# A change to a kernel

A Trainium2 kernel in raw Bass. Each change is traced through the code before it is run; then its result is given, and at the end why.

## The inputs

From the reference program:

~~~python
kernel_name = 'mk_sandwich_d2_jaxref_r8_98d689'
~~~

The reference program's inputs, by name, type and shape:

~~~text
L0_attn_batch: float32 [16, 512, 128]
L0_attn_W_qkv: float32 [128, 384]
L0_attn_u_qkv: float32 [384]
L0_attn_sigma_qkv: float32 [1]
L0_attn_W_proj: float32 [128, 128]
L0_attn_u_proj: float32 [128]
L0_attn_sigma_proj: float32 [1]
L0_ffn_W_gate: float32 [128, 8]
L0_ffn_W1: float32 [8, 128, 512]
L0_ffn_b1: float32 [8, 512]
L0_ffn_W2: float32 [8, 512, 128]
L0_ffn_b2: float32 [8, 128]
L1_attn_Wq: float32 [128, 128]
L1_attn_bq: float32 [128]
L1_attn_Wk: float32 [128, 128]
L1_attn_bk: float32 [128]
L1_attn_Wv: float32 [128, 128]
L1_attn_bv: float32 [128]
L1_attn_Wo: float32 [128, 128]
L1_attn_bo: float32 [128]
L1_attn_pos_emb: float32 [1, 8, 125]
L1_ffn_Win: float32 [128, 64]
L1_ffn_bin_: float32 [64]
L1_ffn_W1: float32 [64, 16]
L1_ffn_b1: float32 [64, 16]
L1_ffn_W2: float32 [64, 16]
L1_ffn_b2: float32 [64]
L1_ffn_Wout: float32 [64, 128]
L1_ffn_bout: float32 [128]
~~~

## The kernel

This version passes the check below. Parts that the changes do not touch are left out, as marked.

~~~python
import concourse.bass as bass
from concourse import mybir
from contextlib import ExitStack
F32 = mybir.dt.float32
BF16 = mybir.dt.bfloat16
ALU = mybir.AluOpType
ACT = mybir.ActivationFunctionType
AX = mybir.AxisListType
P = 128
S, N, D = 16, 512, 128
C = N // P
T = S * C
# ... lines 13 to 25 left out
class Ticks:
    def __init__(self, sem, base=0):
        self.sem, self.base, self.n = sem, base, 0
# ... lines 29 to 33 left out
def await_(eng, passed, sem, value):
    eng.wait_ge(sem, value)
    eng.sem_inc(passed, 1)
def load_and_prepare(nc, a, t, sem):
# ... lines 38 to 42 left out
    def row(v, n):
        return v.rearrange("(o n) -> o n", o=1).broadcast_to([P, n])
    with ExitStack() as ctx:
        def sb(name, shape, dt=F32):
            return ctx.enter_context(nc.sbuf_tensor(name, shape, dt))
# ... lines 48 to 87 left out
        with nc.Block() as block:
# ... lines 89 to 99 left out
            def _(pool):
# ... lines 101 to 108 left out
                last = t.causal[:, N - P:N]
# ... lines 110 to 211 left out
R = S // C
G = 4
XE = 4
GROUPS = C * R
# ... lines 216 to 222 left out
GATES_IN_ROW = {2: 0, 3: 1, 5: 2, 7: 3, 9: 4, 11: 5, 13: 6}
HIGH_AFTER = {(2, 3): 0, (4, 3): 1, (6, 3): 2, (8, 3): 3, (10, 3): 4, (12, 3): 5, (14, 3): 6}
def experts(nc, a, t, sem, sb, bank):
# ... lines 226 to 237 left out
    m.s_total, m.s_y1, m.s_x1 = sem("experts_summed"), sem("experts_normalised"), sem("experts_added")
    m.passed = {k: sem("passed2_" + k) for k in ("vector", "scalar", "pool", "sync")}
    passed = m.passed
    m.xn1, m.xn1_t, m.xn1_t2 = sb("xn1", [P, G, D]), sb("xn1_t", [P, N]), sb("xn1_t2", [P, N])
    m.xe, m.hidden, m.total = sb("xe", [P, XE, N]), sb("hidden", [P, 4, N]), sb("total", [P, G, D])
# ... lines 243 to 313 left out
    def a_rows(act, j):
        await_(act, passed["scalar"], m.s_rstd_p, j + 1)
        for n in range(G):
            ins = act.activation(m.xn1[:, n, :], tile(j, n), ACT.Identity, scale=rstd_p[:, n:n + 1], bias=shift_p[:, n:n + 1])
        ins.then_inc(m.s_xnp, 1)
    def pe_turn_rows(pe, j, bank, s_fill):
        pe.wait_ge(m.s_xnp, j + 1)
        for n in range(G):
            mm = pe.transpose(bank[:, n * P:(n + 1) * P], m.xn1[:, n, :], t.ident[:, :])
# ... lines 323 to 327 left out
    def v_gates(dve, j, bank, s_fill, fill, s_read):
        dve.wait_ge(s_fill, fill)
        dve.tensor_copy(gate[:, :, :], bank[:, 0:G * E].rearrange("p (g e) -> p g e", e=E)).then_inc(s_read, 1)
        await_(dve, passed["vector"], s_read, fill + 1)
        for n in range(G):
            own(dve.max(top[:, n, :], gate[:, n, :]))
        dve.wait_ge(m.s_vec, own.value())
        dve.tensor_tensor(shifted[:, :, :], gate[:, :, :], top[:, :, 0:1].broadcast_to([P, G, E]), ALU.subtract)\
           .then_inc(m.s_gated, 1)
        own(dve.tensor_tensor(keep[:, :, :], gate[:, :, :], top[:, :, 1:2].broadcast_to([P, G, E]), ALU.is_ge))
        dve.wait_ge(m.s_vec, own.value())
    def a_gate_exp(act, j):
        await_(act, passed["scalar"], m.s_gated, j + 1)
        act.activation(gexp[:, :, :], shifted[:, :, :], ACT.Exp).then_inc(m.s_gexp, 1)
# ... lines 342 to 358 left out
    def a_mask(act, bank, s_fill, fill, s_read):
        await_(act, passed["scalar"], s_fill, fill)
        act.activation(m.mask_t[:, :], bank[0:E, :], ACT.Copy).then_inc(s_read, 1)
    mask_from = mask_scratch.rearrange("(o e) n -> o e n", o=1).broadcast_to([P, E, N])
# ... lines 363 to 378 left out
    def a_expert_rows(act, j):
        if j > 0:
            await_(act, passed["scalar"], m.s_xe, E * j)
        act.activation(m.xn1_t[:, :], m.xn1_t2[:, :], ACT.Copy, bias=1.0).then_inc(m.s_xt, 1)
# ... lines 383 to 419 left out
    def a_total(act, j, bank):
        if j > 0:
            await_(act, passed["scalar"], m.s_x1, j)
        await_(act, passed["scalar"], m.s_y, E * F * (j + 1))
        act.activation(m.total[:, :, :], bank[:, :].rearrange("p (g d) -> p g d", g=G), ACT.Copy).then_inc(m.s_total, 1)
    def v_sum_stats(dve, j):
# ... lines 426 to 428 left out
        for n in range(G):
            own(dve.bn_stats(stats_e[:, n, :], m.total[:, n, :]))
# ... lines 431 to 434 left out
    def a_sum_scale(act, j):
        await_(act, passed["scalar"], m.s_total, j + 1)
        await_(act, passed["scalar"], m.s_rstd_e, j + 1)
        for n in range(G):
            ins = act.activation(m.total[:, n, :], m.total[:, n, :], ACT.Identity, scale=rstd_e[:, n:n + 1], bias=shift_e[:, n:n + 1])
        ins.then_inc(m.s_y1, 1)
    def v_sum_add(dve, j):
        dve.wait_ge(m.s_y1, j + 1)
        dve.tensor_tensor(block(j), block(j), m.total[:, :, :], ALU.add).then_inc(m.s_x1, 1)
# ... lines 444 to 446 left out
    m.pe_gates, m.v_gates, m.a_gate_exp, m.v_mask, m.pe_mask, m.a_mask = pe_gates, v_gates, a_gate_exp, v_mask, pe_mask, a_mask
# ... lines 448 to 460 left out
def item_at(b, w, s):
    quad = QUADS * b + w - FIRST_ITEM_QUAD
    return len(ITEM_UNITS) * quad + ITEM_UNITS.index(s) if quad >= 0 and s in ITEM_UNITS else None
def causal_attention(nc, a, t, m, sem):
    scratch = {k: nc.dram_tensor("stack_" + k, [H, PARTS, HD, N], BF16, kind="Internal").ap() for k in "qk"}
# ... lines 466 to 482 left out
    passed = {k: sem("passed_" + k) for k in ("tensor", "vector", "scalar", "pool", "sync")}
    row_fills = ["max1", "turn3", "rows_turned", "gates", "out0", "out1", "max2", "turn0", "mask",
                 "in0", "in1", "max3", "turn1", "in2", "max0", "turn2"]
    before_fills = ["row0_in0", "row0_in1", "row0_in2", "in0", "in1", "in2", "max0"]
    def fills_of(b):
# ... lines 488 to 490 left out
        if b not in GATES_IN_ROW:
            absent |= {"rows_turned", "gates", "mask"}
# ... lines 493 to 500 left out
    def fill_no(b, name):
        return before_fills.index(name) if b < 0 else first_fill[b] + fills_of(b).index(name)
    with ExitStack() as ctx:
        def sb(name, shape, dt=F32):
            return ctx.enter_context(nc.sbuf_tensor(name, shape, dt))
# ... lines 506 to 509 left out
        h_bank = ctx.enter_context(nc.psum_tensor("hidden_bank", [P, 512], F32))
# ... lines 511 to 515 left out
        outs, attn = sb("outs", [P, N]), sb("attn", [P, NQ, D])
        attn_t, rden = sb("attn_t", [P, N]), sb("rden", [P, NQ, 4])
        rest, xn = attn_t, attn_t[:, :].rearrange("p (c d) -> p c d", d=D)
        xn_t, y = sb("xn_t", [P, N]), m.xn1
        stats, mv, rstd = sb("stats", [P, NQ, 6]), sb("mv", [P, NQ, 2]), sb("rstd", [P, NQ])
        stats2, mv2, rstd2 = sb("stats2", [P, NQ, 6]), sb("mv2", [P, NQ, 2]), sb("rstd2", [P, NQ])
        parts = {k: sb("parts_" + k, [P, MR, N], BF16) for k in "qk"}
# ... lines 523 to 543 left out
        def pe_scores_turned(pe, b, par, w, s):
# ... lines 545 to 547 left out
            for n, (kt, p, at) in enumerate(PIECES[s]):
                u, width = 2 * w + p, N - kt * P
                for e in range(2):
                    if n == 0 and e == 0:
                        pe.wait_ge(s_exp, 20 * b + 5 * w + s + 1)
                    mm = pe.matmul(st_bank[:, e, at:at + width], t.k_stack[64 * e:64 * e + KS + MR, par, u, kt * P:(kt + 1) * P],
                                   t.q_stack[64 * e:64 * e + KS + MR, par, u, kt * P:N], start=True, stop=True)
            mm.then_inc(s_st, 1)
        def pe_values(pe, b, par, w, kt):
# ... lines 557 to 561 left out
            for g in range(4):
                mm = pe.matmul(o_bank[32 * g:32 * g + 32, kt * P:N], t.v_ext[:, par, kt, 4 * w + g, :],
                               probs[:, g, KEYS_AT[kt]:KEYS_AT[kt] + N - kt * P], start=(kt == 0), stop=(kt == VALUES_ORDER[-1]),
# ... lines 565 to 596 left out
        def pe_row(pe, b, par, first=False, late=False, last=False):
            late, gates = late or last, GATES_IN_ROW.get(b)
            for w in range(QUADS):
                for s in range(UNITS):
                    pe_scores_turned(pe, b, par, w, s)
                    if not (last and w >= 2):
# ... lines 603 to 613 left out
                    if w == 0 and s == 1 and not last:
                        pe_project_values(pe, fill_no(b, "max1"))
                    if w == 0 and s == 2 and not last:
# ... lines 617 to 619 left out
                    if s == 2 and w == 3 and not last:
                        pe_turn_max(pe, b + 1, 0, fill_no(b, "max0"))
                    if s == 3 and w > 0:
                        pe_turn_outputs(pe, b, w - 1, fill_no(b, f"turn{w - 1}"))
                    if s == 3 and w == 0 and not first:
                        pe_turn_outputs(pe, b - 1, 3, fill_no(b, "turn3"))
                    if w == 2 and s in (0, 1) and not late:
                        pe_project_in(pe, b + 2, s, fill_no(b, f"in{s}"))
                    if w == 3 and s == 0 and not late:
                        pe_project_in(pe, b + 2, 2, fill_no(b, "in2"))
                    if gates is not None and w == 0 and s == 4:
                        pe_fill_wait(pe, fill_no(b, "rows_turned"))
# ... lines 632 to 635 left out
                    if gates is not None and w == 1 and s == 4:
                        pe_fill_wait(pe, fill_no(b, "mask"))
# ... lines 638 to 649 left out
        def v_maxima(dve, b, w, s):
# ... lines 651 to 653 left out
            for kt, p, at in PIECES[s]:
                qt = NQ - 1 - kt
                width = (qt + 1) * P
                for e in range(2):
                    scores = s_bank[:, e, at:at + width]
                    ins = dve.tensor_tensor_reduce(scores, scores, t.causal[:, N - width:N], 1.0, LOWEST, ALU.add, ALU.max,
# ... lines 660 to 704 left out
        def v_row(dve, b, own, first=False, late=False, last=False):
            late, gates = late or last, GATES_IN_ROW.get(b)
            for w in range(QUADS):
                for s in range(UNITS):
                    if not (last and w >= 2):
                        v_maxima(dve, *later(b, w), s)
                    if s == 3 and (w > 0 or not first):
                        v_norm_outputs(dve, own, (w - 1) % QUADS, fill_no(b, f"turn{(w - 1) % QUADS}"))
                    if first and w == 1 and s == 1:
                        dve.wait_ge(t.rest_x_loaded, 16 * (S - 2))
                    if w == 1 and s == 1 and not late:
# ... lines 716 to 718 left out
                    if w == 1 and s == 4 and not late:
# ... lines 720 to 722 left out
                    if w == 2 and s == 1 and not late:
                        v_first_part(dve, own, b + 2, "q", fill_no(b, "in1"))
                    if w == 3 and s == 0 and not late:
# ... lines 726 to 732 left out
                    if gates is not None and w == 1 and s == 0:
                        m.v_gates(dve, gates, misc, s_misc, fill_no(b, "gates") + 1, s_misc_read)
# ... lines 735 to 741 left out
        def a_copy_max(act, b, w, fill):
# ... lines 743 to 745 left out
            act.activation(mrows[:, w % 2, :], turned_max, ACT.Copy).then_inc(s_misc_read, 1)
        def a_exp(act, b, w, s):
# ... lines 748 to 751 left out
            if s < 4:
                at = KEYS_AT[first_kt]
                dst, src = probs[:, 2 * p:2 * p + 2, at:at + N], st_bank[:, :, :]
# ... lines 755 to 759 left out
        def a_copy_outputs(act, b, w, turned=None):
# ... lines 761 to 763 left out
            act.activation(outs[:, :], o_bank[:, :], ACT.Copy).then_inc(s_o_copied, 1)
        def a_copy_misc(act, dst, fill):
            await_(act, passed["scalar"], s_misc, fill + 1)
            act.activation(dst, misc[:, :], ACT.Copy).then_inc(s_misc_read, 1)
        def a_place_values(act, b, par):
# ... lines 769 to 771 left out
            act.activation(t.v_ext[:, par, :, :, 0:HD], misc[:, :].rearrange("p (c h d) -> p c h d", c=NQ, d=HD), ACT.Copy)\
# ... lines 773 to 777 left out
        def turned_before(b, w, first):
            if w >= 2:
                return fill_no(b, f"turn{w - 2}")
# ... lines 781 to 783 left out
        def a_row(act, b, par, first=False, late=False, last=False):
            late, gates = late or last, GATES_IN_ROW.get(b)
            for w in range(QUADS):
                for s in range(UNITS):
# ... lines 788 to 796 left out
                    if w == 0 and s == 1 and not last:
# ... lines 798 to 800 left out
                    if s == 2 and w == 3 and not last:
                        a_copy_max(act, b + 1, 0, fill_no(b, "max0"))
                    if w == 2 and s == 0 and not late:
# ... lines 804 to 806 left out
                    if gates is not None and w == 0 and s == 4:
                        a_copy_misc(act, m.xn1_t2[:, :], fill_no(b, "rows_turned"))
                    if gates is not None and w == 1 and s == 1:
                        m.a_gate_exp(act, gates)
                    if gates is not None and w == 1 and s == 4:
                        m.a_mask(act, misc, s_misc, fill_no(b, "mask") + 1, s_misc_read)
# ... lines 813 to 848 left out
        def p_rstd(pool, m, r, which, b):
            await_(pool, passed["pool"], s_var[which], b + 1)
            pool.tensor_scalar(r[:, :], m[:, :, 1], EPS, None, ALU.add).then_inc(s_shifted[which], 1)
            await_(pool, passed["pool"], s_shifted[which], b + 1)
            pool.tensor_tensor(r[:, :], r[:, :], t.minus_half[:, :], ALU.pow).then_inc(s_rstd[which], 1)
# ... lines 854 to 858 left out
        def p_row(pool, b, first=False, late=False, last=False):
            late, gates = late or last, GATES_IN_ROW.get(b)
            for w in range(QUADS):
                for s in range(UNITS):
# ... lines 863 to 865 left out
                    if s == 1 and w == 3 and not last:
                        p_split_maxima(pool, b + 1, 0, fill_no(b, "max3"))
                    if w == 1 and s == 2 and not late:
                        p_rstd(pool, mv, rstd, "in", b + 2)
                    if w == 1 and s == 3 and not first:
                        p_rstd(pool, mv2, rstd2, "out", b - 1)
                    if w == 2 and s == 2 and not late:
                        p_parts(pool, b + 2, "q", fill_no(b, "in1"))
                    if w == 3 and s == 1 and not late:
# ... lines 875 to 903 left out
        def d_row(sp, b, par, first=False, late=False, last=False):
            late = late or last
            if not last:
                d_load(sp, b + 1, 1 - par)
            for w in range(1, QUADS):
                d_max_rows(sp, par, w, fill_no(b, f"max{w}"))
                if w == 2 and b in GATES_IN_ROW:
                    m.d_mask_low(sp, GATES_IN_ROW[b], s_misc_read, fill_no(b, "mask") + 2)
                if (b, w) in HIGH_AFTER:
                    m.d_mask_high(sp, HIGH_AFTER[b, w])
            if not late:
                await_(sp, passed["sync"], s_stack, 64 * b + 128)
                d_write(sp, b + 2, "q")
            if not last:
# ... lines 918 to 920 left out
            if not late:
# ... lines 922 to 929 left out
        def all_rows(eng, row):
            for b in range(S):
                row(eng, b, b % 2, first=(b == 0), late=(b == S - 2), last=(b == S - 1))
        with nc.Block() as block:
# ... lines 934 to 957 left out
            def _(dve):
# ... lines 959 to 972 left out
                for b in range(S):
                    v_row(dve, b, own, first=(b == 0), late=(b == S - 2), last=(b == S - 1))
# ... lines 975 to 993 left out
            def _(pool):
                m.p_means(pool)
                p_rstd(pool, mv, rstd, "in", 0)
                p_parts(pool, 0, "q", fill_no(-1, "row0_in1"))
                p_parts(pool, 0, "k", fill_no(-1, "row0_in2"))
                p_rstd(pool, mv, rstd, "in", 1)
# ... lines 1000 to 1002 left out
                for b in range(S):
                    p_row(pool, b, first=(b == 0), late=(b == S - 2), last=(b == S - 1))
                m.p_weighted_rows(pool, EARLY_ITEMS // F + 1)
                m.p_weighted_rows(pool, EARLY_ITEMS // F + 2)
                p_rstd(pool, mv2, rstd2, "out", S - 1)
# ... lines 1008 to 1015 left out
                d_write(sp, 1, "k")
                d_max_rows(sp, 0, 0, fill_no(-1, "max0"))
                all_rows(sp, d_row)
SUMMED_BY = 4
# ... lines 1020 to 1050 stand in the diff
    steps = [Step(item, 0, keys=0, gates=7), Step(item, 16, summed=6, keys=1, gates=8),
             Step(item + 16, 16, keys=2)]
    gates = {0: 9, 1: 10, 3: 11, 4: 12, 5: 13, 7: 14, 8: 15}
# ... lines 1054 to 1060 stand in the diff
    steps[-1].last_stages = {MIDDLE: GROUPS - 1}
    return steps
def experts_and_mixing(nc, a, t, m, sem, out):
    x_out = out.rearrange("s (c p) d -> p c s d", p=P)
    steps = all_steps()
    s_vec_k = sem("vector_step_keys")
    s_vec_m, s_vec_q = sem("vector_step_weights"), sem("vector_step_values")
    s_var1, s_shift1, s_rstd1, s_xn1 = sem("variances1"), sem("shifted1"), sem("inverse_dev1"), sem("rows_normalised1")
    s_var2, s_shift2, s_rstd2, s_xn2 = sem("variances2"), sem("shifted2"), sem("inverse_dev2"), sem("rows_normalised2")
    s_m1, s_m1_read = sem("bank_m1_filled"), sem("bank_m1_read")
# ... lines 1071 to 1074 left out
    s_k, s_k_read = sem("kinks_product"), sem("kinks_read")
# ... lines 1076 to 1078 left out
    s_vprod, s_vsum = sem("weighted_values"), sem("weighted_values_summed")
    s_wsum, s_wsum_read = sem("weights_summed"), sem("weight_sums_read")
    s_q, s_q_read = sem("queries_product"), sem("queries_copied")
    s_mixed, s_x2 = sem("mixture_copied"), sem("x_after_last")
    s_out = sem("rows_written")
    passed = {k: sem("passed1_" + k) for k in ("vector", "scalar", "pool", "sync")}
# ... lines 1085 to 1091 stand in the diff
    with ExitStack() as ctx:
        def sb(name, shape, dt=F32):
            return ctx.enter_context(nc.sbuf_tensor(name, shape, dt))
        banks = [ctx.enter_context(nc.psum_tensor(f"rest_bank{i}", [P, 512], F32)) for i in range(7)]
        h_bank, m1, k_bank, mix_bank, m2, w_bank = banks[0:2], banks[2], banks[3], banks[4], banks[5], banks[6]
        inner_bank, outer_bank, z_bank = h_bank[0], h_bank[1], m.y_bank
        y_bank = m.y_bank
        stats1, mv1, rstd1, shift1 = sb("stats1", [P, G, 6]), sb("mv1", [P, G, 2]), sb("rstd1", [P, G]), sb("shift1", [P, G])
        stats2, mv2, rstd2, shift2 = sb("stats2b", [P, G, 6]), sb("mv2b", [P, G, 2]), sb("rstd2b", [P, G]), sb("shift2", [P, G])
        kv = sb("kv", [P, 2 * S, 2 * D])
        kept = sb("kept", [P, R, N])
        q = sb("q", [P, G, D])
        kinks = sb("kinks", [P, 2 * NPOS, G, H])
        prod = sb("prod", [P, S, D])
# ... lines 1106 to 1120 stand in the diff
        kterms += [prod[:, :, :].rearrange("p t c -> p (t c)")[:, n * S * G * H:(n + 1) * S * G * H] for n in range(2)]
        z_t = rows_t
        def tiles(g):
            return t.x[:, G * g:G * g + G, :]
# ... lines 1125 to 1131 stand in the diff
        def pe_fill_wait(pe, name, group):
            pe.wait_ge(s_m1_read, fill_of[name, group])
        def pe_turn_keys(pe, g):
            pe_fill_wait(pe, "turn", g)
            pe.wait_ge(s_xn1, g + 1)
            for j in range(G):
                mm = pe.transpose(m1[:, j * P:(j + 1) * P], m.xn1[:, j, :], t.ident[:, :])
            mm.then_inc(s_m1, 1)
        def pe_keys_values(pe, g, half):
            pe_fill_wait(pe, ("low", "high")[half], g)
            for j in range(2):
                n = 2 * half + j
                mm = pe.matmul(m1[:, j * 2 * D:(j + 1) * 2 * D], kept[:, g % R, n * P:(n + 1) * P], t.w_at[:, D:3 * D],
                               start=True, stop=True)
            mm.then_inc(s_m1, 1)
        def pe_queries(pe, i):
            if i > 1:
                pe.wait_ge(s_wsum_read, i - 1)
            for j in range(G):
                mm = pe.matmul(w_bank[:, j * P:(j + 1) * P], kept[:, i % R, j * P:(j + 1) * P], t.w_at[:, 0:D], start=True, stop=True)
            mm.then_inc(s_q, 1)
        def pe_kinks(pe, i, j):
            pe.wait_ge(s_k_read, 4 * i + j + 1)
            pe.matmul(k_bank[:, :], kept[:, i % R, j * P:(j + 1) * P], t.w_kink[:, :], start=True, stop=True).then_inc(s_k, 1)
        def pe_weight_sums(pe, i):
            pe.wait_ge(s_p, i)
            pe.wait_ge(s_q_read, min(i + 1, GROUPS))
# ... lines 1159 to 1163 left out
        def pe_mix(pe, i, j):
            if j == 0 and i > 1:
                pe.wait_ge(s_mixed, i - 1)
            pe.wait_ge(s_vprod, 4 * (i - 1) + j + 1)
            for k in range(S):
                mm = pe.matmul(mix_bank[:, j * P:(j + 1) * P], weighted(i)[j][:, k, :], t.ident[:, :],
                               start=(k == 0), stop=(k == S - 1), is_transpose=True)
            mm.then_inc(s_vsum, 1)
        def pe_project(pe, i):
# ... lines 1173 to 1177 left out
            for j in range(G):
                mm = pe.matmul(m2[:, j * P:(j + 1) * P], o_t[:, j * P:(j + 1) * P], t.w_o[:, :],
                               start=False, stop=(j == G - 1), skip_group_check=True)
            mm.then_inc(s_m2, 1)
        def pe_turn_last(pe, g):
            pe.wait_ge(s_xn2, g + 1)
            if g == 0:
                pe.wait_ge(m.s_relu, E * F * GROUPS)
# ... lines 1186 to 1190 left out
        def pe_inner(pe, g):
            pe.wait_ge(s_turned2_read, g + 1)
            pe.matmul(inner_bank[:, :], t.w_in[:, :], rows_t[:, :], start=True, stop=True).then_inc(s_in, 1)
# ... lines 1194 to 1199 left out
        def pe_turn_result(pe, g):
            pe.wait_ge(s_z, g + 1)
            if g == 0:
                pe.wait_ge(m.s_total, GROUPS)
# ... lines 1204 to 1213 left out
            if 2 <= k < 2 + K2:
                pe_outer(pe, g, k - 2)
            if k == 2 + K2:
                pe_turn_result(pe, g)
        def pe_step(pe, step):
# ... lines 1219 to 1250 stand in the diff
                hidden_item, product_item = step.hidden_at(k), step.product_at(k)
                if hidden_item is not None:
                    m.pe_hidden(pe, hidden_item, h_bank[hidden_item % 2], hidden_item - 1)
                if product_item is not None:
                    m.pe_expert(pe, product_item, y_bank)
# ... lines 1256 to 1264 left out
        def v_keys_stats(dve, g):
            v_stats(dve, own_k, row(g), stats1, mv1, s_var1, s_rstd1, g)
        def v_logits(dve, own, i, j):
            if j == 0:
                dve.wait_ge(s_q_read, i + 1)
            keys = keys_of(i)[:, :, 0:D]
            own(dve.tensor_tensor(prod[:, :, :], q[:, j, :].unsqueeze(1).broadcast_to([P, S, D]), keys, ALU.mult))
            dve.wait_ge(s_vec_m, own.value())
            ins = dve.tensor_reduce(logits[:, :, j, :], prod[:, :, :].rearrange("p t (h d) -> p t h d", d=HD),
                                    AX.X, ALU.add)
            if j == G - 1:
                ins.then_inc(s_lg, 1)
                dve.wait_ge(s_lg, i + 1)
            else:
                own(ins)
                dve.wait_ge(s_vec_m, own.value())
        def v_positions(dve, own, i):
            dve.wait_ge(s_tanh, 2 * i + 2)
            blocks = pos[:, :, :, :].rearrange("p (b k) g h -> p b k (g h)", k=CUM)
            for k in range(CUM - 2, -1, -1):
                own(dve.tensor_tensor(blocks[:, :, k, :], blocks[:, :, k, :], blocks[:, :, k + 1, :], ALU.add))
                dve.wait_ge(s_vec_m, own.value())
            for b in range(S // CUM - 2, -1, -1):
                own(dve.tensor_tensor(blocks[:, b, :, :], blocks[:, b, :, :],
                                      blocks[:, b + 1, 0, :].unsqueeze(1).broadcast_to([P, CUM, G * H]), ALU.add))
                dve.wait_ge(s_vec_m, own.value())
            dve.wait_ge(s_k_read, 4 * i + 5)
            own(dve.scalar_tensor_tensor(acc[:, :, :, :].rearrange("p t g h -> p (t g h)"),
                                         logits[:, :, :, :].rearrange("p t g h -> p (t g h)"), SCALE,
                                         kinks[:, NPOS:, :, :].rearrange("p t g h -> p (t g h)"), ALU.mult, ALU.add))
            dve.wait_ge(s_vec_m, own.value())
# ... lines 1296 to 1309 left out
        def v_softmax(dve, own, i):
            by_key = lambda x: x[:, :, :, :].rearrange("p t g h -> p (g h) t")
            flat = lambda x: x[:, :, :, :].rearrange("p t g h -> p t (g h)")
            dve.wait_ge(s_vec_m, own.value())
            own(dve.tensor_reduce(peak[:, :], by_key(acc), AX.X, ALU.max))
# ... lines 1315 to 1323 left out
            dve.wait_ge(s_vec_q, own.value())
            flat = acc[:, :, :, :].rearrange("p t g h -> p t (g h)")
            own(dve.tensor_tensor(flat, flat, wsum[:, :].unsqueeze(1).broadcast_to([P, S, G * H]), ALU.mult))
            dve.wait_ge(s_vec_q, own.value())
# ... lines 1328 to 1337 stand in the diff
            v_stats(dve, own, rows, stats2, mv2, s_var2, s_rstd2, 2 * (i - 1) + number)
        def v_mixed_stats(dve, own, i):
            dve.wait_ge(s_m2, i)
            v_stats2(dve, own, i, 1, lambda j: m2[:, j * P:(j + 1) * P])
        def v_mixed_add(dve, own, i):
            g = i - 1
            dve.wait_ge(s_m2_read, i)
            own(dve.tensor_tensor(tiles(g), tiles(g), y2[:, :, :], ALU.add))
            await_(dve, passed["vector"], s_vec_q, own.value())
            v_stats2(dve, own, i, 2, row(g))
        def v_last_stats(dve, own, g):
            dve.wait_ge(s_z_turned, g + 1)
            v_stats(dve, own, lambda j: z_bank[:, j * P:(j + 1) * P], stats3, mv3, s_var3, s_rstd3, g)
        def v_last_add(dve, g):
            dve.wait_ge(s_y3, g + 1)
            dve.tensor_tensor(tiles(g), tiles(g), y3[g % 2][:, :, :], ALU.add).then_inc(s_x2, 1)
        def v_step(dve, step, before):
# ... lines 1355 to 1362 stand in the diff
                m.v_sum_add(dve, step.summed)
            if keys is not None:
                if keys % R > 0:
                    dve.wait_ge(m.s_x1, group_of(keys) + 1)
                v_keys_stats(dve, keys)
            if step.summed is not None and not sum_first:
                m.v_sum_stats(dve, step.summed)
            if BACK in stages_before:
                v_last_stats(dve, own_q, stages_before[BACK])
            if finish:
                v_weight_sums(dve, own_q, i)
                v_values(dve, own_q, i, 0)
                if MIDDLE in stages_before:
                    v_last_add(dve, stages_before[MIDDLE])
                v_values(dve, own_q, i, 1)
                if BACK in stages_before:
                    v_last_add(dve, stages_before[BACK])
            if step.gates is not None:
# ... lines 1381 to 1415 stand in the diff
                        v_last_stats(dve, own_q, stages[MIDDLE])
                v_softmax(dve, own_m, i)
            if finish and not attend:
                v_last_stats(dve, own_q, stages[MIDDLE])
                v_last_add(dve, stages[MIDDLE])
        def a_copy(act, dst, bank, s_fill, fill, s_read):
            await_(act, passed["scalar"], s_fill, fill)
            act.activation(dst, bank, ACT.Copy).then_inc(s_read, 1)
        def a_keys_values(act, g, half):
# ... lines 1425 to 1430 stand in the diff
        def a_kink_heights(act, i, j):
            await_(act, passed["scalar"], s_k, 4 * i + j + 1)
            act.activation(kinks[:, :, j, :], k_bank[:, :].rearrange("p (n h) -> p n h", h=H), ACT.Copy).then_inc(s_k_read, 1)
        def a_scale(act, s_rstd, number, rows, dst, r, shift):
            await_(act, passed["scalar"], s_rstd, number)
            for j in range(G):
                ins = act.activation(dst[:, j, :], rows(j), ACT.Identity, scale=r[:, j:j + 1], bias=shift[:, j:j + 1])
            return ins
        def a_turned_rows(act, g):
            act.wait_ge(s_turned2, g)
            a_scale(act, s_rstd2, 2 * g + 3, row(g), o, rstd_of[:, g, :], shift_of[:, g, :]).then_inc(s_xn2, 1)
        def a_copy_turned_rows(act, g):
            act.wait_ge(s_z_turned, g)
            a_copy(act, rows_t[:, :], inner_bank[:, :], s_turned2, g + 1, s_turned2_read)
        def a_inner(act, g, k):
# ... lines 1446 to 1448 left out
            act.activation(hidden2[:, k % 4, :], inner_bank[:, :], ACT.Relu, scale=t.s_in[:, k:k + 1], bias=t.b_in[:, k:k + 1])\
               .then_inc(s_relu2, 1)
        def a_outer(act, g):
            await_(act, passed["scalar"], s_y2, K2 * g + K2 + 4)
            act.activation(z_t[:, :], outer_bank[:, :], ACT.Identity, bias=t.b_out[:, 0:1]).then_inc(s_z, 1)
        def a_last_rows(act, g):
            if g == 1:
                act.wait_ge(m.s_x1, GROUPS)
            if g > 1:
                act.wait_ge(s_x2, g - 1)
            a_scale(act, s_rstd3, g + 1, lambda j: z_bank[:, j * P:(j + 1) * P], y3[g % 2], rstd3, shift3).then_inc(s_y3, 1)
# ... lines 1460 to 1466 left out
        def a_step(act, step, before):
            i = step.attend if step.attend is not None else GROUPS
            attend, finish, keys = step.attend is not None, step.finish is not None, step.keys
            stages, stages_before = step.last_stages, before.last_stages if before is not None else {}
            if step.summed == GROUPS - 1:
                m.a_total(act, step.summed, y_bank)
            for k in range(STEP_SLOTS):
# ... lines 1474 to 1508 stand in the diff
                for at, g in stages.items():
# ... lines 1510 to 1518 stand in the diff
                    m.a_expert_rows(act, item // (E * F))
                if item is not None and item % (E * F) == 28 and item < E * F * (GROUPS - 1):
                    m.a_expert_rows(act, item // (E * F) + 1)
                if item is not None:
# ... lines 1523 to 1525 left out
            if attend:
                await_(act, passed["scalar"], s_shifted, i + 1)
                act.activation(acc[:, :, :, :], acc[:, :, :, :], ACT.Exp).then_inc(s_p, 1)
            if finish and not attend:
                a_last_rows(act, stages[MIDDLE])
        def p_rstd(pool, mv, r, nm, s_var, s_pool, s_rstd, number):
            await_(pool, passed["pool"], s_var, number)
            pool.tensor_scalar(nm, mv[:, :, 0], -1.0, None, ALU.mult)
            pool.tensor_scalar(r, mv[:, :, 1], EPS, None, ALU.add).then_inc(s_pool, 1)
            await_(pool, passed["pool"], s_pool, 2 * number - 1)
            pool.tensor_tensor(r, r, t.minus_half[:, :], ALU.pow).then_inc(s_pool, 1)
            await_(pool, passed["pool"], s_pool, 2 * number)
            pool.tensor_tensor(nm, nm, r, ALU.mult).then_inc(s_rstd, 1)
        def p_last_root(pool, g):
            if g > 0:
                await_(pool, passed["pool"], s_y3, g)
            p_rstd(pool, mv3, rstd3[:, :], shift3[:, :], s_var3, s_shift3, s_rstd3, g + 1)
        def p_step(pool, step, before):
            i = step.attend if step.attend is not None else GROUPS
            finish, keys = step.finish is not None, step.keys
            stages, stages_before = step.last_stages, before.last_stages if before is not None else {}
            for k in range(STEP_SLOTS):
                if k == (2 if step.sum_is_for_keys() else 5) and step.summed is not None:
                    m.p_sum_root(pool, step.summed)
                if k == (5 if step.sum_is_for_keys() else 2) and keys is not None:
                    if keys > 0:
                        await_(pool, passed["pool"], s_xn1, keys)
                    p_rstd(pool, mv1, rstd1[:, :], shift1[:, :], s_var1, s_shift1, s_rstd1, keys + 1)
                if k == 9 and step.gates is not None:
# ... lines 1555 to 1569 stand in the diff
                    x = item // F
                    if item == step.first_item and item % (E * F) == 0 and before is not None and before.gates == x // E:
                        m.p_weighted_rows(pool, x)
                        m.p_weighted_rows(pool, x + 1)
                    if item % F == 0 and (x + 2) % E > 1:
                        m.p_weighted_rows(pool, x + 2)
                    if item % (E * F) == 30 and item < E * F * (GROUPS - 1) and step.gates != x // E + 1:
                        m.p_weighted_rows(pool, x + 1)
                        m.p_weighted_rows(pool, x + 2)
        def d_out(sp, g):
            await_(sp, passed["sync"], s_x2, g + 1)
            sp.dma_start(x_out[:, g // R, G * (g % R):G * (g % R) + G, :], tiles(g)).then_inc(s_out, 16)
        def d_step(sp, step):
            if step.gates is not None:
                m.d_mask_low(sp, step.gates, s_m1_read, fill_of["mask", step.gates] + 1)
                m.d_mask_high(sp, step.gates)
            for g in step.last_stages.values():
                d_out(sp, g)
        with nc.Block() as block:
# ... lines 1589 to 1598 left out
            def _(act):
                for s, n in ((s_m1_read, 1), (s_k_read, 1), (s_vsum, 1), (s_rstd2, 1)):
# ... lines 1601 to 1608 left out
            def _(sp):
                for step in steps:
                    d_step(sp, step)
                sp.wait_ge(s_out, 16 * GROUPS)
def build(nc, a, out):
    with ExitStack() as ctx:
        class t:
            pass
        def sb(name, shape, dt=F32):
            return ctx.enter_context(nc.sbuf_tensor(name, shape, dt))
# ... lines 1619 to 1633 left out
        with ExitStack() as first:
# ... lines 1635 to 1638 left out
            t.causal = sb0("causal", [P, N])
            t.q_stack, t.k_stack = sb0("q_stack", [P, 2, PAIRS, N], BF16), sb0("k_stack", [P, 2, PAIRS, N], BF16)
# ... lines 1641 to 1654 left out
_OUT = (S, N, D)
# ... lines 1656 to 1670 left out
~~~

## The check

Each version is built for the chip and then run in the instruction-level simulator with its race detector on. The run must end, and the outputs must be finite and agree with the reference within bounds. A version can fail by a data race, a semaphore race, a deadlock, NaN or inf, wrong values, a read of memory that it has not written, or a refusal by the build. The simulator fills memory that was never written with NaN and refuses most reads of bytes that still belong to an earlier tile.

## Change 1, to the kernel above

~~~diff
--- before.py
+++ after.py
@@ -1020,31 +1020,29 @@
 CUM = 4
 LAST_EXPERT_STEP = 10
 FRONT, MIDDLE, BACK = "front", "middle", "back"
-TURN_AT = {FRONT: 2, MIDDLE: 21, BACK: 32}
+TURN_AT = {FRONT: 2, MIDDLE: 17, BACK: 28}
+SUMS_AT, KINKS_AT, MIX_AT, PROJECT_AT = 3, (2, 4, 5, 7), (4, 5, 6, 8), 10
+ATTEND_SLOTS = [0, 1, 2, 4, 6] + list(range(9, 28))
 MIDDLE_STATS_AFTER = 9
 STEP_SLOTS = 46
 def group_of(keys):
     return ROWS_FIRST + ORDER.index(divmod(keys, R))
 class Step:
-    def __init__(self, first_item=None, items=0, summed=None, keys=None, gates=None, attend=None, finish=None):
+    def __init__(self, first_item=None, items=0, summed=None, keys=None, late_keys=None, gates=None, attend=None, finish=None):
         self.first_item, self.items, self.summed, self.keys = first_item, items, summed, keys
         self.gates, self.attend, self.finish = gates, attend, finish
-        self.last_stages = {}
+        self.last_stages, self.late_keys = {}, late_keys
+        self.slots = (ATTEND_SLOTS if attend is not None else list(range(items)))[:items]
         self.queries = 0 if keys == 2 else attend + 1 if attend is not None and attend < GROUPS - 1 else None
     def sum_is_for_keys(self):
         return self.summed is not None and self.keys is not None and self.keys % R > 0 and group_of(self.keys) == self.summed
-    def index_at(self, k):
-        if self.items == 24:
-            return 3 * (k // 4) + k % 4 if k < 32 and k % 4 < 3 else None
-        return k if k < self.items else None
     def hidden_at(self, k):
-        n = self.index_at(k)
-        return None if n is None else self.first_item + n
+        return self.first_item + self.slots.index(k) if k in self.slots else None
     def product_at(self, k):
-        n = self.index_at(k)
-        if n is None and self.items:
-            last = k - (32 if self.items == 24 else self.items)
-            n = self.items + last if last in (0, 1) else None
+        if not self.slots:
+            return None
+        behind = k - self.slots[-1]
+        n = self.slots.index(k) if k in self.slots else self.items - 1 + behind if behind in (1, 2) else None
         return None if n is None or n < 2 else self.first_item + n - 2
 def all_steps():
     item = EARLY_ITEMS + TAIL_ITEMS
@@ -1054,7 +1052,7 @@
     summed = {0: 7, 2: 8, 3: 9, 4: 10, 6: 11, 7: 12, 8: 13, 10: 14, 11: 15}
     for i in range(GROUPS + 1):
         steps.append(Step(item + 32 + 24 * i, 24 if i < 10 else 16 if i == 10 else 0, summed=summed.get(i),
-                          keys=i + 3 if i < GROUPS - 3 else None, gates=gates.get(i),
+                          keys=R - 1 if i == 0 else None, late_keys=i + R if i < GROUPS - R else None, gates=gates.get(i),
                           attend=i if i < GROUPS else None, finish=i - 1 if i > 0 else None))
         if LAST_EXPERT_STEP < i < GROUPS:
             steps[-1].last_stages = {at: 3 * (i - LAST_EXPERT_STEP - 1) + n for n, at in enumerate((FRONT, MIDDLE, BACK))}
@@ -1085,7 +1083,8 @@
     fills, fill_of = 0, {}
     for step in steps:
         for name, group in (("turn", step.keys), ("low", step.keys), ("high", step.keys),
-                            ("rows_turned", step.gates), ("gates", step.gates), ("mask", step.gates)):
+                            ("rows_turned", step.gates), ("gates", step.gates), ("mask", step.gates),
+                            ("turn", step.late_keys), ("low", step.late_keys), ("high", step.late_keys)):
             if group is not None:
                 fills += 1
                 fill_of[name, group] = fills
@@ -1106,15 +1105,16 @@
         logits, pos, acc = sb("logits", [P, S, G, H]), sb("pos", [P, S, G, H]), sb("acc", [P, S, G, H])
         kterm = logits
         peak, wsum = sb("peak", [P, G * H]), sb("wsum", [P, G * H])
-        o, o_t, y2 = sb("o", [P, G, D]), sb("o_t", [P, N]), sb("y2", [P, G, D])
+        o_t, late = sb("o_t", [P, N]), sb("late", [P, 4, N])
+        o, y2 = (late[:, n, :].rearrange("p (g d) -> p g d", d=D) for n in (0, 1))
         rstd_of, shift_of = sb("rstd_of", [P, GROUPS, G]), sb("shift_of", [P, GROUPS, G])
         stats3, mv3, rstd3, shift3 = sb("stats3", [P, G, 6]), sb("mv3", [P, G, 2]), sb("rstd3", [P, G]), sb("shift3", [P, G])
-        rows_t = sb("rows_t", [P, N])
-        y3 = [sb("y3", [P, G, D]), m.total]
+        rows_t = late[:, 2, :]
+        y3 = [late[:, 3, :].rearrange("p (g d) -> p g d", d=D), m.total]
         hidden2 = sb("hidden2", [P, 4, N])
         spare = hidden2[:, :, :].rearrange("p k n -> p (k n)").rearrange("p (t c) -> p t c", c=D)
         by_key = lambda x: x.rearrange("p k n -> p (k n)").rearrange("p (t c) -> p t c", c=D)
-        two_buffers = [spare, prod[:, :, :], spare, spare]
+        three_buffers = [spare, prod[:, :, :], by_key(late[:, :, :]), spare]
         four_buffers = [by_key(m.mask_all[:, 0:4, :]), by_key(m.mask_all[:, 4:8, :]),
                         by_key(m.hidden[:, :, :]), by_key(m.xe[:, :, :])]
         kterms = [kterm[:, :, :, :].rearrange("p t g h -> p (t g h)")]
@@ -1125,7 +1125,7 @@
         def row(g):
             return lambda j: t.x[:, G * g + j, :]
         def weighted(i):
-            return four_buffers if i > LAST_EXPERT_STEP else two_buffers
+            return four_buffers if i > LAST_EXPERT_STEP else three_buffers
         def keys_of(g):
             return kv[:, S * (g // R % 2):S * (g // R % 2) + S, :]
         own_k, own_m, own_q = Ticks(s_vec_k), Ticks(s_vec_m), Ticks(s_vec_q)
@@ -1219,32 +1219,37 @@
             i = step.attend if step.attend is not None else GROUPS
             finish = step.finish is not None
             for k in range(STEP_SLOTS):
-                if k == 19 and step.queries is not None:
+                if k == 15 and step.queries is not None:
                     pe_queries(pe, step.queries)
                 if step.attend is not None:
-                    if k in (4, 6, 9, 14):
-                        pe_kinks(pe, i, (4, 6, 9, 14).index(k))
+                    if k in KINKS_AT:
+                        pe_kinks(pe, i, KINKS_AT.index(k))
                 if step.keys is not None:
                     if k == 7:
                         pe_turn_keys(pe, step.keys)
                     if k in (8, 9):
                         pe_keys_values(pe, step.keys, k - 8)
                 if step.gates is not None:
-                    if k == 13:
+                    if k == 9:
                         pe_fill_wait(pe, "rows_turned", step.gates)
                         m.pe_turn_rows(pe, step.gates, m1, s_m1)
-                    if k == 15:
+                    if k == 11:
                         pe_fill_wait(pe, "gates", step.gates)
                         m.pe_gates(pe, m1, s_m1)
-                    if k == 24:
+                    if k == 20:
                         pe_fill_wait(pe, "mask", step.gates)
                         m.pe_mask(pe, step.gates, m1, s_m1)
+                if step.late_keys is not None:
+                    if k == 21:
+                        pe_turn_keys(pe, step.late_keys)
+                    if k in (23, 24):
+                        pe_keys_values(pe, step.late_keys, k - 23)
                 if finish:
-                    if k == 1:
+                    if k == SUMS_AT:
                         pe_weight_sums(pe, i)
-                    if k in (5, 7, 10, 13):
-                        pe_mix(pe, i, (5, 7, 10, 13).index(k))
-                    if k == 15:
+                    if k in MIX_AT:
+                        pe_mix(pe, i, MIX_AT.index(k))
+                    if k == PROJECT_AT:
                         pe_project(pe, i)
                 for at, g in step.last_stages.items():
                     pe_last_stage(pe, g, k - TURN_AT[at])
@@ -1328,10 +1333,10 @@
         def v_values(dve, own, i, j):
             values = keys_of(i - 1)[:, :, D:2 * D].rearrange("p t (h d) -> p t h d", d=HD)
             weights = acc[:, :, j, :].unsqueeze(3).broadcast_to([P, S, H, HD])
-            if i > LAST_EXPERT_STEP:
+            if j == 0:
                 dve.wait_ge(s_vsum, 4 * (i - 1) + 1)
-            elif j != 1:
-                dve.wait_ge(s_vsum, 4 * (i - 1) + (1, None, 2, 4)[j])
+            if j == 3 and i <= LAST_EXPERT_STEP:
+                dve.wait_ge(s_vsum, 4 * (i - 1) + 2)
             dve.tensor_tensor(weighted(i)[j].rearrange("p t (h d) -> p t h d", d=HD), weights, values, ALU.mult)\
                .then_inc(s_vprod, 1)
         def v_stats2(dve, own, i, number, rows):
@@ -1355,8 +1360,10 @@
             i = step.attend if step.attend is not None else GROUPS
             attend, finish, keys = step.attend is not None, step.finish is not None, step.keys
             stages, stages_before = step.last_stages, before.last_stages if before is not None else {}
-            sum_first, early = step.sum_is_for_keys(), attend and finish and i % R > 0
-            if early:
+            sum_first = step.sum_is_for_keys()
+            if attend and finish:
+                if i % R == 0:
+                    dve.wait_ge(s_m1_read, fill_of["high", i + R - 1] + 1)
                 v_logits(dve, own_m, i, 0)
             if sum_first:
                 m.v_sum_stats(dve, step.summed)
@@ -1381,35 +1388,39 @@
                 m.v_row_stats(dve, step.gates)
             if finish:
                 v_values(dve, own_q, i, 2)
+                v_values(dve, own_q, i, 3)
+                if i <= LAST_EXPERT_STEP:
+                    dve.wait_ge(s_vsum, 4 * (i - 1) + 3)
+            if attend and not finish:
+                dve.wait_ge(s_m1_read, fill_of["high", i + R - 1] + 1)
+                v_logits(dve, own_m, i, 0)
+            if attend:
+                v_logits(dve, own_m, i, 1)
             if step.summed is not None and not sum_first:
                 m.v_sum_add(dve, step.summed)
-            if attend and i % R == 0:
-                dve.wait_ge(s_m1_read, fill_of["high", i + R - 1] + 1)
-            if finish and i <= LAST_EXPERT_STEP:
-                dve.wait_ge(s_vsum, 4 * (i - 1) + 3)
-            if attend and not early:
-                v_logits(dve, own_m, i, 0)
-            if finish:
-                v_values(dve, own_q, i, 3)
             if attend:
-                v_logits(dve, own_m, i, 1)
-                if FRONT in stages:
-                    v_last_stats(dve, own_q, stages[FRONT])
                 v_logits(dve, own_m, i, 2)
-            if step.gates is not None:
-                m.v_gates(dve, step.gates, m1, s_m1, fill_of["gates", step.gates], s_m1_read)
             if finish:
                 v_mixed_stats(dve, own_q, i)
+            if FRONT in stages:
+                v_last_stats(dve, own_q, stages[FRONT])
             if attend:
                 v_logits(dve, own_m, i, 3)
             if finish:
                 v_mixed_add(dve, own_q, i)
+            if step.gates is not None:
+                m.v_gates(dve, step.gates, m1, s_m1, fill_of["gates", step.gates], s_m1_read)
             if FRONT in stages:
                 v_last_add(dve, stages[FRONT])
+            if step.late_keys is not None:
+                if step.late_keys % R > 0:
+                    dve.wait_ge(m.s_x1, group_of(step.late_keys) + 1)
+                v_keys_stats(dve, step.late_keys)
+            if attend:
+                v_positions(dve, own_m, i)
             if step.gates is not None:
                 m.v_mask(dve, step.gates)
             if attend:
-                v_positions(dve, own_m, i)
                 for n in range(NPOS):
                     v_kink(dve, own_m, n)
                     if MIDDLE in stages and n == MIDDLE_STATS_AFTER:
@@ -1425,6 +1436,13 @@
             await_(act, passed["scalar"], s_m1, fill_of[("low", "high")[half], g])
             at = G * (g % (2 * R)) + 2 * half
             act.activation(kv[:, at:at + 2, :], m1[:, :].rearrange("p (g d) -> p g d", g=2), ACT.Copy).then_inc(s_m1_read, 1)
+        def a_keys_rows(act, g):
+            a_scale(act, s_rstd1, g + 1, row(g), m.xn1, rstd1, shift1).then_inc(s_xn1, 1)
+        def a_kept_rows(act, g):
+            if g >= R:
+                act.wait_ge(s_k, 4 * (g - R + 1))
+            await_(act, passed["scalar"], s_m1, fill_of["turn", g])
+            act.activation(kept[:, g % R, :], m1[:, :], ACT.Copy, bias=1.0).then_inc(s_m1_read, 1)
         def a_queries(act, i):
             await_(act, passed["scalar"], s_q, i + 1)
             act.activation(q[:, :, :], w_bank[:, :].rearrange("p (g d) -> p g d", g=G), ACT.Copy).then_inc(s_q_read, 1)
@@ -1474,35 +1492,38 @@
                 if k == (5 if step.sum_is_for_keys() else 8) and step.summed is not None:
                     m.a_sum_scale(act, step.summed)
                 if k == 6 and keys is not None:
-                    a_scale(act, s_rstd1, keys + 1, row(keys), m.xn1, rstd1, shift1).then_inc(s_xn1, 1)
+                    a_keys_rows(act, keys)
                 if k == 7 and keys is not None:
-                    if keys >= R:
-                        act.wait_ge(s_k, 4 * (keys - R + 1))
-                    await_(act, passed["scalar"], s_m1, fill_of["turn", keys])
-                    act.activation(kept[:, keys % R, :], m1[:, :], ACT.Copy, bias=1.0).then_inc(s_m1_read, 1)
+                    a_kept_rows(act, keys)
                 if k in (9, 10) and keys is not None:
                     a_keys_values(act, keys, k - 9)
-                if k == 20 and step.queries is not None:
+                if k == 20 and step.late_keys is not None:
+                    a_keys_rows(act, step.late_keys)
+                if k == 22 and step.late_keys is not None:
+                    a_kept_rows(act, step.late_keys)
+                if k in (24, 25) and step.late_keys is not None:
+                    a_keys_values(act, step.late_keys, k - 24)
+                if k == 16 and step.queries is not None:
                     a_queries(act, step.queries)
-                if k in (5, 7, 10, 15) and attend:
-                    a_kink_heights(act, i, (5, 7, 10, 15).index(k))
-                if k == 11 and step.gates is not None:
+                if k - 1 in KINKS_AT and attend:
+                    a_kink_heights(act, i, KINKS_AT.index(k - 1))
+                if k == 7 and step.gates is not None:
                     m.a_rows(act, step.gates)
-                if k == 13 and step.gates is not None:
+                if k == 10 and step.gates is not None:
                     a_copy(act, m.xn1_t2[:, :], m1[:, :], s_m1, fill_of["rows_turned", step.gates], s_m1_read)
-                if k == 14 and finish:
+                if k == MIX_AT[-1] + 1 and finish:
                     await_(act, passed["scalar"], s_vsum, 4 * i + 1)
                     act.activation(o_t[:, :], mix_bank[:, :], ACT.Copy).then_inc(s_mixed, 1)
-                if k == 18 and finish:
+                if k == 13 and finish:
                     a_scale(act, s_rstd2, 2 * i, lambda j: m2[:, j * P:(j + 1) * P], y2, rstd2, shift2).then_inc(s_m2_read, 1)
-                if k == 19 and attend:
+                if k == 14 and attend:
                     await_(act, passed["scalar"], s_lg, i + 1)
                     act.activation(pos[:, :, :, :], logits[:, :, :, :], ACT.Tanh, scale=0.5 * SCALE).then_inc(s_tanh, 1)
                     await_(act, passed["scalar"], s_tanh, 2 * i + 1)
                     act.activation(pos[:, :, :, :], pos[:, :, :, :], ACT.Copy, scale=0.5, bias=0.5).then_inc(s_tanh, 1)
-                if k == 3 and BACK in stages_before:
+                if k == 6 and BACK in stages_before:
                     a_last_rows(act, stages_before[BACK])
-                if k == 16 and FRONT in stages:
+                if k == 13 and FRONT in stages:
                     a_last_rows(act, stages[FRONT])
                 if k == TURN_AT[BACK] + 2 + K2 and MIDDLE in stages and attend:
                     a_last_rows(act, stages[MIDDLE])
@@ -1510,9 +1531,9 @@
                     a_last_stage(act, g, k - TURN_AT[at])
                     if k == TURN_AT[at] + 2 + K2:
                         a_outer(act, g)
+                if k == 15 and step.gates is not None:
+                    m.a_gate_exp(act, step.gates)
                 if k == 20 and step.gates is not None:
-                    m.a_gate_exp(act, step.gates)
-                if k == 24 and step.gates is not None:
                     m.a_mask(act, m1, s_m1, fill_of["mask", step.gates], s_m1_read)
                 item = step.hidden_at(k)
                 if item is not None and k == 0 and before is not None and before.items == 0:
@@ -1555,15 +1576,18 @@
                     m.p_row_root(pool, step.gates)
                 if k == 3 and BACK in stages_before:
                     p_last_root(pool, stages_before[BACK])
-                if k == 15 and FRONT in stages:
+                if k == 13 and FRONT in stages:
                     p_last_root(pool, stages[FRONT])
-                if k == 16 and finish:
+                if k == 11 and finish:
                     if i > 1:
                         await_(pool, passed["pool"], s_m2_read, i - 1)
                     p_rstd(pool, mv2, rstd2[:, :], shift2[:, :], s_var2, s_shift2, s_rstd2, 2 * i - 1)
-                if k == 20 and finish:
+                if k == 15 and finish:
                     p_rstd(pool, mv2, rstd_of[:, i - 1, :], shift_of[:, i - 1, :], s_var2, s_shift2, s_rstd2, 2 * i)
-                if k == 30 and MIDDLE in stages:
+                if k == 16 and step.late_keys is not None:
+                    await_(pool, passed["pool"], s_xn1, step.late_keys)
+                    p_rstd(pool, mv1, rstd1[:, :], shift1[:, :], s_var1, s_shift1, s_rstd1, step.late_keys + 1)
+                if k == 27 and MIDDLE in stages:
                     p_last_root(pool, stages[MIDDLE])
                 item = step.hidden_at(k)
                 if item is not None:
~~~

### Trace

**1. Hunks in order.**
- Constants: `TURN_AT` moves to 2/17/28. `SUMS_AT`, `KINKS_AT`, `MIX_AT`, `PROJECT_AT` and `ATTEND_SLOTS` are new.
- `Step`: gains `late_keys` and `slots`; `hidden_at`/`product_at` are rewritten.
- `all_steps`: step i=0 has `keys=3`; steps i<12 have `late_keys=i+4`.
- `fill_of` (m1 fill numbers, `s_m1`/`s_m1_read`): late turn/low/high come after mask.
- Buffers: `late` [P,4,N] holds `o`, `y2`, `rows_t`, `y3[0]` and serves as the third weighted buffer.
- PE: new slots for queries, kinks, gates, late keys, sums, mix and project.
- DVE: `v_values` waits and the `v_step` order change.
- ACT: `a_keys_rows`/`a_kept_rows` are split out, and most slots move.
- Pool: root slots move, and a late root is added at k=16.

**2. Slots.** `ATTEND_SLOTS` has 5+19=24 entries, 0,1,2,4,6,9..27. With 16 items it ends at 19. Outside attention, `slots` is 0..15. For products, index n gives item n-2; with 24 items, k=28 and 29 give n=24 and 25, hence items 22 and 23. Every product appears once. `items=0` gives an empty list, which is guarded. The first-item sequence is unaltered.

**3. Buffer `late`.** Space: four [P,512] fp32 buffers go and one [P,4,512] arrives, so the sum is unchanged. Is `late` overwritten while PE mixes from it?
- `v_values(i,2)` writes it after `v_values(i,0)` waits `s_vsum >= 4(i-1)+1`, which (preset 1) means every earlier mix has ended.
- `y2` is written by ACT after `s_rstd2`, which follows `m2`, the projection and all four mixes.
- `v_mixed_add` reads `y2` and waits on its own tick before the next `v_values`.
- At step 11 ACT writes `o`, having already awaited `s_vsum` 41 in step 10.

The sharing is ordered.

**4. `prod` and `spare`.** `v_values(i,3)` rewrites `spare` after `4(i-1)+2`, so mix 0 has ended. `v_logits(i,1)` rewrites `prod` after `4(i-1)+3`, so mix 1 has ended. The early `v_logits(i,0)` relies on the previous step's wait of that kind. Closed.

**5. Keys.** `late_keys=i+4` fills the other half of `kv`. At i=4, key 8 lands on key 0's place while `v_values` reads `keys_of(3)`. However, `v_keys_stats(8)` follows all four `v_values` on DVE, and ACT's late rows need the root from it. `kept[g%R]` is rewritten after `s_k >= 4(g-R+1)`, hence after its last kinks. Closed. `ORDER` is left out, so the `s_x1` waits cannot be fully computed.

**6. m1 order on PE.** By k: turn 7, low 8, high 9, rows_turned 9 (below high in the code), gates 11, mask 20, late turn 21, low 23, high 24. This equals the `fill_of` order.

ACT's reads: turn 7, low 9, high 10, rows_turned 10, mask 20, late 22/24/25. Each PE fill waits for the previous read, so the ACT slot of that read must be reachable without PE work behind the wait.
- Late turn at PE 21 needs the mask read at ACT 20: reachable.
- Late low at 23 needs ACT 22: reachable.
- Late high at 24 needs the low read at ACT 24, which stands above the item code of that slot: reachable.
- High at 9 needs the low read at ACT 9, also above the item code: reachable.
- rows_turned at PE 9 needs the high read at ACT **10**: followed next.

**7. Step 1 by hand: `Step(item, 16, summed=6, keys=1, gates=8)`.** Step 0 makes fills 1..6. Step 1 has turn=7, low=8, high=9, rows_turned=10. `s_m1_read` starts at 1 through the preset.

PE at k=9 runs `pe_keys_values(pe, step.keys, k - 8)` with half 1, so fill 9 is issued. Next comes `pe_fill_wait(pe, "rows_turned", step.gates)`, which waits for `s_m1_read >= 10`, that is, the preset plus nine reads, the high read among them. Only below that does the k=9 pass reach `m.pe_hidden(pe, hidden_item, ...)`. `slots` is 0..15, so a hidden item exists at k=9: index 9.

ACT at k=9 runs `a_keys_values(act, keys, 0)`, the eighth read, bringing `s_m1_read` to 9. It then goes to `item = step.hidden_at(k)`, the same index 9, and `if item is not None:`. The body (1523 to 1525) is left out. ACT has to read the hidden bank for its relu, and this loop offers the item only at that slot, with no tail slot for a delayed last item. The relu of item 9 therefore waits for PE's hidden product 9. The high read is in ACT's k=10 pass, behind it.

So PE waits for ACT's k=10, ACT's k=9 waits for PE's hidden 9, and that stands behind PE's wait. Can another engine supply the tenth read? In step 1 DVE reads m1 only in `v_gates`, for a later fill. No.

**8. Does the old order show the same?** There rows_turned was at PE 13, while the high read was at ACT 10, reached after hidden 9, which PE issued with no such wait. The cycle is new, made by moving 13 to 9. Step 0 has no items, so ACT reaches 10 there and the step passes. Step i=0 (`keys=3`, `gates=9`, slot 9 in `ATTEND_SLOTS`) would repeat the cycle. The Trainium skill states that ACT's queue is strict FIFO, and PE's window only pulls weight loads ahead. Neither escapes a blocked wait.

**9. Other slots.** `a_rows` at ACT 7 waits for pool 9, whose items below k=9 reuse `xe` of already issued hidden items: no cycle. `a_kept_rows` precedes `a_rows` at k=7, so `xn1` is safe. `xn1_t2` is rewritten at k=10; for i=1 `a_expert_rows(9)` runs at slot 6, before it. Kinks at PE 2,4,5,7 are read at ACT 3,5,6,8, and the next kinks' waits fall at reachable slots. The FRONT last stage and the mixing chain (DVE stats, pool 11, ACT 13) advance in order.

**10. Weighing.** The buffer sharing holds. The cycle in step 1 at k=9 arises on every schedule, given the relu in its own slot, and comes before any wrong value can leave. The forecast is a hang of PE and ACT, with the other engines stopping behind them.

Verdict before the run: it deadlocks (chance of passing: 8 in 100).

### Result

The version deadlocked.

~~~text
DeadlockException: Deadlock detected!
simulate(): machine quiescent with 6 timeline(s) still parked — deadlock:
  Core 0: PE waits for ACT, ACT waits for PE.
  Core 0: PE is stuck at I-16667 (EventSemaphore, just before kernel.py:322): bank_m1_read (Sem192) is 9 and must be >= 10. ACT I-24103 (Activation, kernel.py:1438) would add 1, but comes 3 instructions after I-24099, where ACT is stuck; 66 more instructions would add to it.
  Core 0: ACT is stuck at I-24099 (EventSemaphore, just before kernel.py:406): hidden_ready (Sem124) is 233 and must be >= 234. PE I-16673 (Matmult, kernel.py:401) would add 1, but comes 5 instructions after I-16667, where PE is stuck; 278 more instructions would add to it.
  Core 0: SP is stuck at I-28204 (EventSemaphore, just before kernel.py:368): bank_m1_read (Sem192) is 9 and must be >= 13. ACT I-24103 (Activation, kernel.py:1438) would add 1, but comes 3 instructions after I-24099, where ACT is stuck; 66 more instructions would add to it.
  Core 0: PL is stuck at I-27041 (EventSemaphore, just before kernel.py:392): hidden_ready (Sem124) is 233 and must be >= 236. PE I-16673 (Matmult, kernel.py:401) would add 1, but comes 5 instructions after I-16667, where PE is stuck; 278 more instructions would add to it.
  Core 0: DVE is stuck at I-21140 (TensorCopy, kernel.py:330): bank_m1_filled (Sem191) is 9 and must be >= 11. PE I-16671 (Matmult, kernel.py:322) would add 1, but comes 4 instructions after I-16667, where PE is stuck; 65 more instructions would add to it.
~~~

## Trying a fix

Step 7 found it: PE I-16667 is the `rows_turned` wait at k=9, `bank_m1_read` 9 against 10. ACT I-24099 awaits `hidden_ready` 234, which PE I-16673 gives behind that wait. Slot 10 lets hidden 9 out first and still precedes gates at 11.

~~~diff
--- before.py
+++ after.py
@@ -1231,5 +1231,5 @@
                         pe_keys_values(pe, step.keys, k - 8)
                 if step.gates is not None:
-                    if k == 9:
+                    if k == 10:
                         pe_fill_wait(pe, "rows_turned", step.gates)
                         m.pe_turn_rows(pe, step.gates, m1, s_m1)
~~~

At k=10 PE has already issued hidden 9, so ACT reaches the high read, which stands above its item code, and then the rows_turned copy of the same slot. Fill order is kept, step i=0 is cured too, and the projection at 10 needs only ACT 9. No buffer or count changes. The risk is a later fault that the first deadlock hid, above all the late keys' `s_x1` waits or the shifted last stages. Chance of passing: 77 in 100.

The patched version passed the check.

The pass confirms the cure: each former wait ends once rows_turned stands at 10, and the late keys' `s_x1` waits and the shifted last stages, which the forecast feared, complete in the simulator; the patched version was not run on a chip. That the projection "needs only ACT 9" rested on the left-out lines of `pe_project`. The patch adds no wait and gives up one slot of the four by which rows_turned was moved forward.

## Why change 1 failed

A PE wait placed above slot k's hidden product may need only ACT work that precedes ACT's item of slot k. The rule comes from the order of the code in the two slot loops, each of which an engine runs in program order. Before the change the rows_turned wait stood at 13, after hidden 9 to 12 had been issued.

A chip would hang too: neither blocked queue can pass its wait.

The trace in hindsight. The forecast of a deadlock was right, and step 7 decided it. Recounted from first item 224, index 9 is item 233, the 234th. The one slip in step 7 is its "tenth read": the missing read is the ninth, and only with the preset is it the tenth increment of `s_m1_read`, as the step's own count above that sentence has it.

Step 7 rested on the left-out relu body for ACT's wait; the message confirms it. Step 9 judged the Pool with `p_weighted_rows` left out. The first run supports it for this step, since ACT had got past `a_rows` and Pool was parked further on. Step 5 left `ORDER` open; the failing run stopped before any `s_x1` wait of `late_keys`, and the patched version completes them all. The repeat in step i=0 that step 8 names was never reached in the failing run; the patched version lacks it, because its rows_turned stands at 10.

To carry over. When slots of an interleaved schedule are moved, list for each moved PE wait the read that must satisfy it, and check that the engine which makes that read reaches it without anything that PE issues only after the wait, in the same slot or a later one.
